# Two hyperbolic graph convolutions, then an edge-MLP message layer averaged per node

A Trainium2 kernel in raw Bass, and a series of changes to it. Each change is traced through the code, then its result is given.

The kernel applies two graph layers to 3125 nodes and 103125 edges, then an edge network whose messages are summed per node and divided by the node's edge count plus one. Edges are taken in 51 groups of 2048. Where runtime flags read by `in_order` allow it, one-hot matmuls sum each group into a 72-column window of `aggTw` or `RT`; otherwise `any_order` gathers rows and scans every window. Tensor writes PSUM, Vector and Scalar evacuate it and do the elementwise work, Pool gathers and clears, and Sync moves tables and results by DMA. All ordering between engines is by explicit semaphores, with `folded_ps`, `ht_set` and `rows_ps` ordering the step between layers and `fin_ps` and `fin_set` the final product and its stores.

## The inputs

The reference program's inputs, by name, type and shape:

~~~text
x: float32 [3125, 64]
src: int32 [103125]
dst: int32 [103125]
edge_weight: float32 [103125]
L0_gnn_W0: float32 [64, 64]
L0_gnn_b0: float32 [64]
L0_gnn_W1: float32 [64, 64]
L0_gnn_b1: float32 [64]
L1_gnn_W1: float32 [128, 128]
L1_gnn_b1: float32 [128]
L1_gnn_W2: float32 [128, 64]
L1_gnn_b2: float32 [64]
~~~

## The kernel

This version passes the check below. Parts that the changes do not touch are left out, as marked.

~~~python
import math
import concourse.bass as bass
from concourse import mybir
from contextlib import ExitStack
N = 3125
F = 64
HID = 128
E = 103125
PN = 125
NB = N // PN
TE = 128
GT = 16
GE = GT * TE
NG = -(-E // GE)
PAIRS = (NG - 1) // 2
AHEAD = 2
TILES = (NG + AHEAD) * GT
LAST = -(-(E - (NG - 1) * GE) // TE)
NS = 128
FIELDS = 5
CB = 7
EB = 26
DB = EB // 2
TURNS, TAIL = divmod(NG, 2)
CHUNKS = [range(b, min(b + CB, NB)) for b in range(0, NB, CB)]
W = 72
HW = W // 2
HR = 3 * HW
NV = -(-N // W)
NW = N + W
SECOND = 6
PRIMED = 2
QUADS = [range(b, min(b + 4, NB)) for b in range(0, NB, 4)]
EIGHTS = [range(b, min(b + 8, NB)) for b in range(0, NB, 8)]
OWN = 2048.0
assert OWN >= GE
MIN_NORM = 1e-15
MAXNORM = 1.0 - 0.004
ATANH_MAXNORM = math.atanh(MAXNORM)
ARENA = 30928
ARTANH = [1.0 / k for k in (13, 11, 9, 7, 5, 3)]
SMALL = 0.3
def gnn_kernel(nc, x, src_t, dst_t, w_t, w0T, b0, w1T, b1, W1, eb1, W2, eb2, out):
    f32, bf16, i32 = mybir.dt.float32, mybir.dt.bfloat16, mybir.dt.int32
    ALU = mybir.AluOpType
    ACT = mybir.ActivationFunctionType
    X = mybir.AxisListType.X
    ctx = ExitStack()
    with ctx:
        def sb(name, shape, dt=f32):
            return ctx.enter_context(nc.sbuf_tensor(name, shape, dt))
        def sem(name):
            return ctx.enter_context(nc.semaphore(name))
        xt_d = nc.dram_tensor("xt_table", (N, F), f32, kind="Internal").ap()
        p_d = nc.dram_tensor("p_table", (N, HID), f32, kind="Internal").ap()
        qf_d = nc.dram_tensor("q_full", (N, HID), f32, kind="Internal").ap()
        slot_d = nc.dram_tensor("slot_rows", (NG + AHEAD, 2 * EB * NS), bf16, kind="Internal").ap()
        a_d = nc.dram_tensor("adjacency", (NG, 128, NB * W), f32, kind="Internal").ap()
        q_d = nc.dram_tensor("q_table", (NW, 3 * HID), bf16, kind="Internal").ap()
# ... lines 60 to 63 left out
        A = sb("A", [PN, NB, F])
# ... lines 65 to 67 left out
        B = Bw[0:PN, :].rearrange("p (b f) -> p b f", b=NB)
        C = Cw[0:PN, :].rearrange("p (b f) -> p b f", b=NB)
        HT = HTw[0:F + 1, 0:NB * PN].rearrange("f (b p) -> f b p", b=NB)
        aggTw = sb("aggTw", [128, NW])
        RT = sb("RT", [HID, NW])
# ... lines 73 to 80 left out
        ZQ = sb("ZQ", [W, 3 * HID], bf16)
# ... lines 82 to 113 left out
        def carve(words, dt=f32, parts=128):
            at[0] += words
            assert at[0] <= ARENA, at[0]
            view = arena[0:parts, at[0] - words:at[0]]
            return view if dt == f32 else view.bitcast(dt)
        BK = [carve(GT * DB, bf16).rearrange("p (t b) -> p t b", b=EB) for _ in range(2)]
        S1 = [carve(GT * NS // 2, bf16).rearrange("p (s t) -> p s t", t=GT) for _ in range(2)]
        GF = [carve(GT * FIELDS * DB, bf16).rearrange("p (t f b) -> p t f b", f=FIELDS, b=EB)
              for _ in range(2)]
        OS = [carve(NB * 64, bf16).rearrange("p (b n) -> p b n", b=NB) for _ in range(2)]
        OD = carve(NB * HW, bf16).rearrange("p (b w) -> p b w", w=W)
        WD = [carve(3 * NB * HW, bf16).rearrange("p (c b w) -> p c b w", c=3, w=W) for _ in range(2)]
        AB = [carve(NB * W).rearrange("p (b w) -> p b w", w=W) for _ in range(2)]
        ABS = AB + [arena[:, i * NB * W:(i + 1) * NB * W].rearrange("p (b w) -> p b w", w=W)
                    for i in range(SECOND - 2)]
        offb = [carve(GT, bf16).rearrange("p (t d) -> p t d", d=2) for _ in range(2)]
        OC = [carve(GT * W // 2, bf16).rearrange("p (t w) -> p t w", w=W) for _ in range(2)]
# ... lines 131 to 137 left out
        PQ = carve(NB * HID)[0:PN].rearrange("p (b h) -> p b h", h=HID)
        P3 = carve(NB * 3 * HID // 2, bf16, PN).rearrange("p (b c h) -> p b c h", c=3, h=HID)
        GP = [carve(GT * HID).rearrange("p (t h) -> p t h", h=HID) for _ in range(2)]
# ... lines 141 to 156 left out
        RQ = carve(NB * HID, parts=PN).rearrange("p (b h) -> p b h", h=HID)
        assert at[0] <= end - NB * HID
        at[0] = end - NB * HID
        QF = carve(NB * HID, parts=PN).rearrange("p (b h) -> p b h", h=HID)
        RP = QF
        G = GP[0][:, 0:GT // 2, :].rearrange("p t (a f) -> p (t a) f", a=2)
        M = H0.rearrange("p t h -> p (t h)")[:, 0:GT * (F + 1)].rearrange("p (t f) -> p t f", t=GT)
# ... lines 164 to 167 left out
        PS = ctx.enter_context(nc.psum_tensor("PS", [128, 4096], f32))
        MU = PS[0:PN, 0:NB * F].rearrange("p (b f) -> p b f", b=NB)
        def bank(n):
            return PS[:, 512 * n:512 * n + 512]
# ... lines 172 to 184 left out
        FOLDS = [(c, min(500, N - c)) for c in range(0, N, 500)]
# ... lines 186 to 209 left out
        def counts(name, n=1):
            made = [sem(f"{name}{i}") for i in range(n)]
            loop_sems.extend(made)
            return made if n > 1 else made[0]
        def nth(i):
            return i + 1 + PRIMED
# ... lines 216 to 241 left out
        def groups(eng, body):
            body(0, 0, 0)
            with eng.Fori(0, PAIRS) as j:
                body(2 * j + 1, 1, j)
                body(2 * j + 2, 0, j + 1)
        def turns(eng, body):
            body(0, 0)
            body(1, 1)
            with eng.Fori(1, TURNS) as j:
                body(2 * j, 0)
                body(2 * j + 1, 1)
            if TAIL:
                body(NG - 1, 0)
        def is_last(g):
            return isinstance(g, int) and g == NG - 1
        def from_third(g):
            return not (isinstance(g, int) and g < 2)
# ... lines 259 to 267 left out
        def window(eng, group):
            return eng.value_load(tabi[0:1, bass.ds(group, 1)], min_val=0, max_val=N - 1)
        def in_order(eng, stage):
            eng.wait_ge(table_set if stage == 0 else ranks_checked, 1)
            return eng.value_load(oki[0:1, stage:stage + 1], min_val=0, max_val=1)
        @block.sync
        def _(sp):
# ... lines 275 to 284 left out
            sp.dma_start(W1b[F:F + 1, :], eb1.partition_broadcast(1)).then_inc(weights_in, 16)
            sp.dma_start(W2_sb[:, :], W2[:, :]).then_inc(weights_in, 16)
            sp.wait_ge(consts_set, 15)
            sp.dma_start(q_d[N:NW, :], ZQ[:, :]).then_inc(q_tail, 16)
# ... lines 289 to 297 left out
            def store_rows(g, k):
                sp.wait_ge(row_set, nth(g))
                last = slot_d[bass.ds(g, 1), :]
                sp.dma_start(last.rearrange("g (b s) -> (g b) s", s=NS), slot_row[k][:, :])\
                    .then_inc(row_stored, 16)
            def load_blocks(g, k, n, c):
                if not (isinstance(g, int) and g < SECOND):
                    sp.wait_ge(applied2, nth(g - SECOND))
                sp.dma_start(ABS[k].rearrange("p b w -> p (b w)"),
                             a_d[bass.ds(g, 1), :, :].rearrange("g p w -> (g p) w")).then_inc(a_in[k], 16)
            def any_indices(i):
                with sp.Fori(0, NG) as g:
                    sp.wait_ge(any_rows[i], nth(g - 1))
                    sp.dma_start(idx[0][:, :], src_t[:, bass.ds(g * GT, GT)]).then_inc(any_idx[i], 16)
            def store_table(l):
                sp.wait_ge(xt_set, l + 1)
                sp.dma_start(xt_d.rearrange("(p b) f -> p b f", b=NB), A[:, :, :]).then_inc(xt_stored, 16)
# ... lines 315 to 328 left out
            def by_sixteens(dest, source):
                return [(dest[ps], source[ps]) for ps in (slice(0, 112), slice(112, PN))]
            def load_rows(g):
                row = slot_d[bass.ds(g, 1), :].rearrange("g s -> (g s)")
                sp.wait_ge(s_source_set, nth(g - 1))
                sp.dma_start(src_bc, row[0:NB * NS].partition_broadcast(128)).then_inc(bc_in, 16)
                sp.wait_ge(s_spread_set, nth(g - 1))
                sp.dma_start(dst_bc, row[EB * NS:(EB + NB) * NS].partition_broadcast(112)).then_inc(bc_in, 16)
            sp.wait_ge(norm_in, 3)
            with sp.If(fast == 1):
# ... lines 339 to 348 left out
            def load_q(dest, base, done):
                for part in range(3):
                    sp.dma_start(dest[HW * part:HW * part + HW, :, :],
                                 q_d[bass.ds(base, W), HID * part:HID * part + HID]
                                 .rearrange("(a n) h -> n a h", a=2)).then_inc(done, 16)
            def load_window(g, k):
                if from_third(g):
                    sp.wait_ge(s_t_done, nth(len(QUADS) * (g - 1) - 1))
                load_q(qs[k], window(sp, g), qs_in[k])
            def load_next(g, k):
                if not is_last(g):
                    load_rows(g + 1)
                    load_window(g + 1, 1 - k)
            with sp.If(fast == 1):
                sp.wait_ge(q3_set, len(QUADS))
                for d, s in by_sixteens(q_d[0:N, :].rearrange("(p b) f -> p (b f)", b=NB),
                                        Q3.rearrange("p b c f -> p (b c f)")):
                    sp.dma_start(d, s).then_inc(q_stored, 16)
                sp.wait_ge(q_stored, 32)
                sp.wait_ge(q_tail, 16)
                load_window(0, 0)
                turns(sp, load_next)
            for n, b in ((2, slice(0, 16)), (len(EIGHTS), slice(16, NB))):
                sp.wait_ge(fin_set, n)
                for d, s in by_sixteens(out.rearrange("(p b) f -> p b f", b=NB)[:, b, :], A[:, b, :]):
                    sp.dma_start(d, s).then_inc(out_stored, 16)
            sp.wait_ge(out_stored, 64)
            sp.wait_ge(q_tail, 16)
        @block.gpsimd
        def _(pool):
            pool.memset(ones[:, :], 1.0).then_inc(consts_set, 1)
            pool.memset(ident[:, :], 0.0).then_inc(consts_set, 1)
            pool.iota(rampi[:, :], [[1, 128]], base=0, channel_multiplier=0).then_inc(consts_set, 1)
# ... lines 382 to 399 left out
            pool.sem_inc(primed, 1)
            pool.memset(aggTw[:, :], 0.0).then_inc(agg_cleared, 1)
            def any_gather(i, table, dest):
                with pool.Fori(0, NG) as g:
# ... lines 404 to 406 left out
                    for t in range(GT):
                        pool.indirect_dma_start(dest[:, t, :], None, table[:, :],
                                                bass.IndirectOffsetOnAxis(ap=idx[0][:, t:t + 1], axis=0))\
                            .then_inc(any_gathered[i], 16)
                    if i == 2:
                        pool.wait_ge(any_qidx[i], nth(g))
                        pool.sem_inc(begun, 1)
                        for t in range(GT):
                            pool.indirect_dma_start(GP[1][:, t, :], None, qf_d[:, :],
                                                    bass.IndirectOffsetOnAxis(ap=idx[1][:, t:t + 1], axis=0))\
                                .then_inc(any_gathered_q[i], 16)
            fast = in_order(pool, 1)
            for l in range(2):
                if l == 1:
                    with pool.If(fast == 1):
                        pool.wait_ge(folded_ps, len(FOLDS))
                        pool.wait_ge(rows_ps, 1)
                        pool.memset(degree, 0.0).then_inc(agg_cleared, 1)
                        pool.memset(aggTw[:, :], 0.0).then_inc(agg_cleared, 1)
                with pool.If(fast == 0):
                    pool.wait_ge(xt_stored, 16 * (l + 1))
                    any_gather(l, xt_d, G)
            with pool.If(fast == 0):
                pool.wait_ge(p_stored, 32)
                pool.wait_ge(qf_stored, 16)
                any_gather(2, p_d, GP[0])
        @block.scalar
        def _(sc):
            done = {"asked": 0, "answers": 0, "squares": 0}
            def answer(fn):
                done["asked"] += 1
                done["answers"] += 1
                sc.wait_ge(asked, done["asked"])
                nc.scalar.activation(ans[0:PN, :], arg[0:PN, :], fn).then_inc(answered, 1)
            def answer_tanh():
                answer(ACT.Sqrt)
                sc.wait_ge(answered, done["answers"])
                done["answers"] += 1
                nc.scalar.activation(arg[0:PN, :], ans[0:PN, :], ACT.Tanh).then_inc(answered, 1)
            def square(dst, source):
                done["squares"] += 1
                sc.wait_ge(square_asked, done["squares"])
                nc.scalar.activation(dst, source, ACT.Square).then_inc(square_set, 1)
            def copy_ht(e):
                for c, bs in enumerate(QUADS):
                    sc.wait_ge(ht_ps, len(QUADS) * e + c + 1)
                    ps = bank(c)[0:F, 0:PN * len(bs)].rearrange("f (b p) -> f b p", p=PN)
                    nc.scalar.activation(HT[0:F, bs[0]:bs[-1] + 1, :], ps, ACT.Copy).then_inc(ht_quad, 1)
            def take_slots(g, k):
                sc.wait_ge(slots_done, nth(g))
# ... lines 457 to 470 left out
            def take_rows(g, k):
                sc.wait_ge(row_done, nth(g))
                sc.wait_ge(row_saved, nth(g - 2))
                nc.scalar.activation(slot_row[k][:, :], row_t_ps, ACT.Copy).then_inc(row_set, 1)
# ... lines 475 to 490 left out
            for l in range(2):
                sc.wait_ge(mu_ps, l + 1)
                square(B[:, :, :], MU)
                answer_tanh()
                answer(ACT.Sqrt)
                answer(ACT.Ln)
                if l == 0:
                    fast = in_order(sc, 0)
                    with sc.If(fast == 1):
                        take_slots(0, 0)
                        take_rows(0, 0)
                        groups(sc, evict)
                    fast = in_order(sc, 1)
                if l == 0:
                    for i, (c, n) in enumerate(FOLDS):
                        sc.wait_ge(folded_ps, i + 1)
                        nc.scalar.activation(HT[0:F, :, c // NB:(c + n) // NB],
                                             fold_ps[i][:, 0:n].rearrange("f (p b) -> f b p", b=NB),
                                             ACT.Relu).then_inc(ht_set, 1)
                square(B[:, :, :], sums_ps[l])
                answer(ACT.Sqrt)
                if l == 1:
                    answer_tanh()
            answer(ACT.Sqrt)
            copy_ht(1)
            def quad(table, c):
                return table[:, QUADS[c][0]:QUADS[c][-1] + 1]
            for c in range(len(QUADS)):
# ... lines 519 to 521 left out
                nc.scalar.activation(quad(P3, c)[:, :, 0, :], quad(PQ, c), ACT.Copy).then_inc(p_first, 1)
            with sc.If(fast == 0):
                for c in range(len(QUADS)):
                    sc.wait_ge(q_ps, c + 1)
# ... lines 526 to 557 left out
        def _(ve):
# ... lines 559 to 561 left out
            def link(ins):
                n_vec[0] += 1
                ins.then_inc(vec, 1)
                ve.wait_ge(vec, n_vec[0])
            def post(expr):
                n_ask[0] += 1
                expr.then_inc(asked, 1)
            def take():
                n_answer[0] += 1
                ve.wait_ge(answered, n_answer[0])
            def ask(expr):
                post(expr)
                take()
            def ask_square():
                n_square[0] += 1
                ve.sem_inc(square_asked, 1)
            def squares_ready():
                ve.wait_ge(square_set, n_square[0])
            P_ = slice(0, PN)
            def row(i):
                return rows[P_, i, :]
            a_, s_ = arg[P_, :], ans[P_, :]
            SS, S, NX, ATN, T, Q_, Z, T1, T2, T3, AC, BC = range(12)
            def tt(o, i, j, op):
                link(ve.tensor_tensor(o, i, j, op))
            def ts(o, i, c1, op1, c2=None, op2=ALU.bypass):
                link(ve.tensor_scalar(o, i, c1, c2, op1, op2))
            def clamp_scale(o, ss):
                ask(ve.tensor_scalar(a_, ss, MIN_NORM, None, ALU.max))
                link(ve.reciprocal(row(T1), s_))
                ts(o, row(T1), ATANH_MAXNORM, ALU.mult, 1.0, ALU.min)
# ... lines 593 to 598 left out
            def wide(r):
                return r.unsqueeze(2).broadcast_to([PN, NB, F])
# ... lines 601 to 609 left out
            def linear(l):
# ... lines 611 to 660 left out
                ve.tensor_tensor(A[:, :, :], A[:, :, :], C[:, :, :], ALU.add).then_inc(xt_set, 1)
            ve.memset(HT[F:F + 1, :, :], 1.0).then_inc(consts_set, 1)
            ve.memset(ZQ[:, :], 0.0).then_inc(consts_set, 1)
            ve.wait_ge(edges_in, 48)
# ... lines 665 to 679 left out
            def twice(table):
                return table.unsqueeze(2).broadcast_to([128, TILES, 2])
# ... lines 682 to 704 left out
            link(ve.scalar_tensor_tensor(u[3], offT[:, :], 0.0, u[2], ALU.is_ge, ALU.mult))
            ve.tensor_reduce(flag[:, 0:1], u[3], X, ALU.add).then_inc(norm_in, 1)
            ve.wait_ge(base_ps, 2)
            link(ve.tensor_scalar(flag[:, 1:2], PS[:, 3072:3073], float(E), None, ALU.is_equal))
# ... lines 709 to 729 left out
            def pairs(ap, n):
                return ap.rearrange("p (n d) -> p n d", d=2).unsqueeze(1).broadcast_to([128, n, ap.shape[1] // 2, 2])
            def bucket_edges(g, k):
                ve.wait_ge(prefix_done, nth(g - 2))
                ve.wait_ge(field_set, nth(g - 2))
                nc.vector.tensor_tensor(BK[k].rearrange("p t (b d) -> p t b d", d=2), pairs(rampb[:, 0:EB], GT),
                                        bktT[:, bass.ds(g * GT, GT), :].unsqueeze(2).broadcast_to([128, GT, DB, 2]),
                                        ALU.is_equal).then_inc(bucket_set, 1)
            def edge_fields(g, k):
                ve.wait_ge(bucket_set, nth(g))
# ... lines 740 to 745 left out
            def rank_edges(g):
                ve.wait_ge(prefix_done, nth(g))
                with nc.allow_low_precision(reason="a rank below 256 is exact"):
                    nc.vector.tensor_reduce(rankT[:, bass.ds(g * GT, GT)], prefix_ps, X, ALU.max).then_inc(rank_set, 1)
            def rank_onehots(g, k):
                ve.wait_ge(slots_done, nth(g - 2))
                ve.wait_ge(rank_set, nth(g))
                nc.vector.tensor_tensor(S1[k], slot_of,
                                        rankT[:, bass.ds(g * GT, GT)].unsqueeze(1).broadcast_to([128, NS, GT]),
                                        ALU.is_equal).then_inc(slot1_set, 1)
            def slot_destinations(g, k):
                ve.wait_ge(slots_set, nth(g))
                ve.wait_ge(third_set, nth(3 * g - 1))
                nc.vector.tensor_tensor(OD.rearrange("p b (w d) -> p b w d", d=2), pairs(ramp1b[:, :], NB),
                                        slots[k][:, 1, 0:NB, :].unsqueeze(2).broadcast_to([128, NB, HW, 2]),
                                        ALU.is_equal).then_inc(dst1_set, 1)
            def slot_sources(g, k):
                ve.wait_ge(blocks_done[-1], nth(g - 2))
                nc.vector.tensor_tensor(OS[k].rearrange("p b (n d) -> p b n d", d=2), pairs(rampb[:, :], NB),
                                        slots[k][:, 0, 0:NB, :].unsqueeze(2).broadcast_to([128, NB, 64, 2]),
                                        ALU.is_equal)
# ... lines 767 to 774 left out
            def add_sums(g):
# ... lines 776 to 779 left out
                nc.vector.tensor_tensor(win, win, agg_ps, ALU.add).then_inc(added, 1)
            def ask_ranks():
                ve.tensor_reduce(flag[:, 2:3], rankT, X, ALU.max).then_inc(ranks_max, 1)
                ve.wait_ge(ranks_max, 1)
                ve.tensor_scalar(flag[:, 3:4], flag[:, 2:3], float(NS - 1), None, ALU.is_le).then_inc(ranks_set, 1)
            def first_layer():
                def body(g, k):
                    rank_edges(g + 1)
                    bucket_edges(g + 2, k)
                    edge_fields(g + 1, 1 - k)
                    rank_onehots(g + 1, 1 - k)
                    slot_destinations(g, k)
                    slot_sources(g, k)
                    slot_weights(g, k)
                    if not (isinstance(g, int) and g < 2):
                        add_sums(g - 2)
                bucket_edges(0, 0)
                bucket_edges(1, 1)
                rank_edges(0)
                edge_fields(0, 0)
                rank_onehots(0, 0)
                for g in range(3):
                    body(g, g % 2)
                with ve.Fori(0, PAIRS - 1) as j:
                    body(2 * j + 3, 1)
                    body(2 * j + 4, 0)
                ve.wait_ge(rank_set, nth(NG))
                ask_ranks()
                add_sums(NG - 2)
                add_sums(NG - 1)
                ve.wait_ge(added, nth(NG - 1))
                ve.wait_ge(prefix_done, nth(NG - 1 + AHEAD))
                ve.wait_ge(slots_done, nth(NG))
            def second_layer():
                def body(g, _, n, k):
                    ve.wait_ge(cone_set, nth(g - 2))
                    nc.vector.tensor_copy(offb[k], offT[:, bass.ds(g * GT, GT)].unsqueeze(2)
                                          .broadcast_to([128, GT, 2])).then_inc(cdloc_set, 1)
                    ve.wait_ge(cdloc_set, nth(g))
                    ve.wait_ge(counted, nth(g - 2))
                    shape = [128, GT, HW, 2]
                    nc.vector.tensor_tensor(OC[k].rearrange("p t (w d) -> p t w d", d=2),
                                            rampb[:, 0:W].rearrange("p (w d) -> p w d", d=2).unsqueeze(1)
                                            .broadcast_to(shape),
                                            offb[k].unsqueeze(2).broadcast_to(shape),
                                            ALU.is_equal).then_inc(cone_set, 1)
                    base = window(ve, g)
                    ve.wait_ge(applied2, nth(g))
                    ve.wait_ge(added2, 2 * g + PRIMED)
                    win = aggTw[:, bass.ds(base, W)]
                    nc.vector.tensor_tensor(win, win, agg2_ps[k], ALU.add).then_inc(added2, 1)
                    ve.wait_ge(counted, nth(g))
                    win = degree[:, bass.ds(base, W)]
                    nc.vector.tensor_tensor(win, win, cnt_ps, ALU.add).then_inc(added2, 1)
                second_groups(ve, body)
                ve.wait_ge(added2, 2 * NG + PRIMED)
            def any_order(i):
                dest = RT if i == 2 else aggTw[0:F, :]
                source = any_ps if i == 2 else any_ps[0:F, :]
                if i < 2:
                    if i == 0:
                        ve.wait_ge(agg_cleared, 1)
                    else:
                        ve.wait_ge(folded_ps, len(FOLDS))
                    ve.memset(aggTw[:, :], 0.0).then_inc(any_cleared, 1)
                    ve.memset(degree, 0.0).then_inc(any_cleared, 1)
                    ve.memset(M[:, :, F:F + 1], 1.0).then_inc(any_cleared, 1)
                    ve.wait_ge(any_cleared, 3 * (i + 1))
                with ve.Fori(0, NG) as g:
                    cols = bass.ds(g * GT, GT)
                    if i == 2:
                        ve.wait_ge(any_rows[i], nth(g - 1))
                        nc.vector.tensor_scalar(idx[1][:, :], dstT[:, cols], 0.0, None, ALU.max)\
                            .then_inc(any_qidx[i], 1)
                        ve.wait_ge(any_gathered_q[i], 16 * GT * (g + 1))
                    ve.wait_ge(any_gathered[i], 16 * GT * (g + 1))
                    ve.wait_ge(any_sum[i], NV * g + PRIMED)
                    if i == 2:
                        nc.vector.tensor_tensor(GP[0], GP[0], GP[1], ALU.add).then_inc(any_dloc[i], 1)
                        ve.wait_ge(any_dloc[i], (NV + 1) * g + 1 + PRIMED)
                        nc.vector.tensor_scalar(H0, GP[0], 0.0, None, ALU.max).then_inc(any_rows[i], 1)
                    else:
                        nc.vector.tensor_tensor(M[:, :, 0:F], G, wT[:, cols].unsqueeze(2)
                                                .broadcast_to([128, GT, F]), ALU.mult).then_inc(any_rows[i], 1)
                    with ve.Fori(0, NV) as v:
                        n = g * NV + v
                        ve.wait_ge(any_onehot[i], nth(n - 1))
                        nc.vector.tensor_scalar(dloc[0][:, :], dstT[:, cols], vtab[:, bass.ds(v, 1)], None,
                                                ALU.subtract).then_inc(any_dloc[i], 1)
                        ve.wait_ge(any_dloc[i], nth(n + (g + 1 if i == 2 else 0)))
                        ve.wait_ge(any_sum[i], nth(n - 1))
                        for t in range(GT):
                            last = nc.vector.tensor_scalar(O0[:, t, :], ramp[:, 0:W], dloc[0][:, t:t + 1],
                                                           None, ALU.is_equal)
                        last.then_inc(any_onehot[i], 1)
                        ve.wait_ge(any_sum[i], nth(n))
                        ve.wait_ge(any_added[i], nth(n - 1))
                        if i < 2:
                            win = degree[:, bass.ds(v * W, W)]
                            nc.vector.tensor_tensor(win, win, any_ps[F:F + 1, :], ALU.add)
                        win = dest[:, bass.ds(v * W, W)]
                        nc.vector.tensor_tensor(win, win, source, ALU.add).then_inc(any_added[i], 1)
                ve.wait_ge(any_added[i], nth(NG * NV - 1))
            def answer_ranks():
                ve.wait_ge(ranks_ps, 1)
                link(ve.tensor_scalar(flag[:, 4:5], ranks_flag_ps, 128.0, None, ALU.is_equal))
                link(ve.tensor_scalar(flag[:, 4:5], flag[:, 4:5], flag[:, 1:2], None, ALU.mult))
                ve.tensor_copy(oki[0:1, 1:2], flag[0:1, 4:5]).then_inc(ranks_checked, 1)
            def act_scales(l):
                ve.sem_inc(sums_set, 1)
                ve.wait_ge(rows_ps, l + 1)
                ask_square()
                squares_ready()
                link(ve.tensor_reduce(row(Q_), B[:, :, :], X, ALU.add))
                clamp_scale(row(S), row(Q_))
                if l == 1:
                    link(ve.scalar_tensor_tensor(C[:, :, :], sums_ps[l], 0.0, B[:, :, :], ALU.is_gt, ALU.mult))
                    link(ve.tensor_reduce(row(SS), C[:, :, :], X, ALU.add))
                    tt(row(T), row(S), row(S), ALU.mult)
                    tt(row(SS), row(SS), row(T), ALU.mult)
                    tanh_scale(row(T), row(NX), row(SS))
                    tt(row(S), row(S), row(T), ALU.mult)
            for l in range(2):
                linear(l)
                if l == 0:
                    fast = in_order(ve, 0)
                    with ve.If(fast == 1):
                        ve.wait_ge(xt_set, 1)
                        ve.wait_ge(agg_cleared, 1)
                        first_layer()
                    with ve.If(fast == 0):
                        ask_ranks()
                    answer_ranks()
                    fast = in_order(ve, 1)
                else:
                    with ve.If(fast == 1):
                        ve.wait_ge(xt_set, 2)
                        ve.wait_ge(agg_cleared, 3)
                        second_layer()
                with ve.If(fast == 0):
                    any_order(l)
                act_scales(l)
            link(ve.scalar_tensor_tensor(A[:, :, :], sums_ps[1], 0.0, wide(row(S)), ALU.max, ALU.mult))
            tt(x_sb[:, :, :], x_sb[:, :, :], A[:, :, :], ALU.add)
            layer_norm(A[:, :, :], x_sb[:, :, :])
            ve.sem_inc(norm_in, 1)
            ve.wait_ge(counts_ps, 1)
            link(ve.tensor_copy(row(Z), PS[0:PN, 3584:3584 + NB]))
            ts(row(Z), row(Z), 1.0, ALU.add, 1.0, ALU.max)
            link(ve.reciprocal(row(Z), row(Z)))
            tt(x_sb[:, :, :], x_sb[:, :, :], b2b[P_, :].unsqueeze(1).broadcast_to([PN, NB, F]), ALU.add)
            link(ve.memset(RT[:, N:NW], 0.0))
            def quad(table, c):
                return table[:, QUADS[c][0]:QUADS[c][-1] + 1]
# ... lines 934 to 954 left out
            def spread_onehots(g, k):
# ... lines 956 to 958 left out
                nc.vector.tensor_scalar(OTs[k].rearrange("p b s -> p (b s)"), src_bc[0:PN, :], colp[0:PN, :], None,
                                        ALU.is_equal).then_inc(s_source_set, 1)
                for a in range(2):
                    last = nc.vector.tensor_scalar(OTd[k][a].rearrange("p b s -> p (b s)"), dst_bc[0:HR, :],
                                                   halfp[0:HR, 2 + a:3 + a], None, ALU.is_equal)
                last.then_inc(s_spread_set, 1)
            def sum_onehots(g, k):
                ve.wait_ge(s_sum_done, nth(g - 2))
                nc.vector.tensor_tensor(Os[k], ramp[:, 1:1 + W].unsqueeze(1).broadcast_to([128, NB, W]),
                                        slot_dst[:, bass.ds(g, 1), :].rearrange("p g b -> p (g b)")
                                        .unsqueeze(2).broadcast_to([128, NB, W]),
                                        ALU.is_equal).then_inc(s_onehot_set, 1)
            def add_messages(g):
                base = window(ve, g)
# ... lines 973 to 976 left out
            def add_step(g, k):
                if from_third(g):
                    add_messages(g - 2)
                if not is_last(g):
                    spread_onehots(g + 1, 1 - k)
                    sum_onehots(g + 1, 1 - k)
            with ve.If(fast == 1):
                spread_onehots(0, 0)
                sum_onehots(0, 0)
                ve.wait_ge(self_set, 1)
                ve.wait_ge(q_stored, 32)
                turns(ve, add_step)
                add_messages(NG - 2)
                add_messages(NG - 1)
                ve.wait_ge(rt_added, nth(NG - 1))
            with ve.If(fast == 0):
                any_order(2)
            ve.sem_inc(fin_ps, 1)
            for c, bs in enumerate(EIGHTS):
                b = slice(bs[0], bs[-1] + 1)
                ve.wait_ge(fin_ps, c + 2)
                tt(A[:, b, :], MU[:, b, :], wide(row(Z))[:, b, :], ALU.mult)
                ve.tensor_tensor(A[:, b, :], A[:, b, :], x_sb[:, b, :], ALU.add).then_inc(fin_set, 1)
        @block.tensor
        def _(pe):
            mm = nc.tensor.matmul
            pe.wait_ge(primed, 1)
            node_halves = (slice(0, F), slice(F, PN))
            def transposes():
                for c, bs in enumerate(QUADS):
                    for i, b in enumerate(bs):
                        last = nc.tensor.transpose(bank(c)[0:F, PN * i:PN * i + PN], A[:, b, :], ident[0:PN, 0:PN])
                    last.then_inc(ht_ps, 1)
            def product(weights, by_quad):
                for c, bs in enumerate(QUADS):
                    if by_quad:
                        pe.wait_ge(ht_quad, c + 1)
                    for b in bs:
                        for ps in node_halves:
                            last = mm(MU[ps, b, :], HT[0:F, b, ps], weights, start=True, stop=True)
                return last
# ... lines 1018 to 1020 left out
            mm(PS[:, 3584:3584 + NG + AHEAD], ones[0:1, :], dstT[0:1, :].rearrange("p (g t) -> p g t", t=GT)[:, :, 0],
               start=True, stop=True).then_inc(base_ps, 1)
            pe.wait_ge(norm_in, 1)
            mm(PS[:, 3072:3073], ones[:, :], flag[:, 0:1], start=True, stop=True).then_inc(base_ps, 1)
            pe.wait_ge(norm_in, 2)
            pe.wait_ge(table_set, 1)
            transposes()
            pe.wait_ge(weights_in, 16 * 9)
            product(w0_sb[:, :], True).then_inc(mu_ps, 1)
            def prefix(g, k):
                pe.wait_ge(bucket_set, nth(g))
                pe.wait_ge(rank_set, nth(g - 1))
                mm(prefix_ps, before[:, :], BK[k], start=True, stop=False)
                mm(prefix_ps, minus, onesb[0:1, 0:EB].unsqueeze(1).broadcast_to([1, GT, EB]), start=False, stop=False)
# ... lines 1035 to 1038 left out
            def fill_slots(g, k):
# ... lines 1040 to 1044 left out
                last.then_inc(slots_done, 1)
            def blocks(g, k):
                pe.wait_ge(onehots_set, nth(g))
                for c, bs in enumerate(CHUNKS):
# ... lines 1049 to 1056 left out
            def slot_rows(g, k):
                pe.wait_ge(slots_set, nth(g))
                pe.wait_ge(row_set, nth(g - 1))
                mm(row_t_ps, slots[k][:, 0:2, :, 0].rearrange("p f b -> p (f b)"), identb[:, :], start=True, stop=True)\
                    .then_inc(row_done, 1)
            def apply(done, sums, adjacency):
                for b in range(NB):
                    half = slice(F * (b % 2), F * (b % 2) + F)
                    last = mm(sums[half, :], A[:, b, :], adjacency[0:PN, b, :], start=(b < 2), stop=(b >= NB - 2))
                last.then_inc(done, 1)
            def first_apply(g, k):
                pe.wait_ge(blocks_set[-1], nth(g))
                pe.wait_ge(added, nth(g - 1))
                apply(applied, agg_ps, AB[k])
            def sum_flags():
                pe.wait_ge(ranks_set, 1)
                mm(ranks_flag_ps, ones[:, :], flag[:, 3:4], start=True, stop=True).then_inc(ranks_ps, 1)
            def first_body(g, k, n):
                prefix(g + 2, k)
# ... lines 1076 to 1090 left out
            def any_order(i):
                with pe.Fori(0, NG) as g:
                    with pe.Fori(0, NV) as v:
                        n = g * NV + v
                        pe.wait_ge(any_rows[i], nth(g))
                        pe.wait_ge(any_onehot[i], nth(n))
                        pe.wait_ge(any_added[i], nth(n - 1))
                        for t in range(GT):
                            last = mm(any_ps if i == 2 else any_ps[0:F + 1, :],
                                      H0[:, t, :] if i == 2 else M[:, t, :], O0[:, t, :],
                                      start=(t == 0), stop=(t == GT - 1))
                        last.then_inc(any_sum[i], 1)
            for l in range(2):
                if l == 0:
                    fast = in_order(pe, 0)
                    with pe.If(fast == 1):
                        prefix(0, 0)
                        prefix(1, 1)
                        fill_slots(0, 0)
                        slot_rows(0, 0)
                        pe.wait_ge(xt_set, 1)
                        groups(pe, first_body)
                        sum_flags()
                        first_apply(NG - 1, 0)
                        pe.wait_ge(row_set, nth(NG))
                    with pe.If(fast == 0):
                        sum_flags()
                    fast = in_order(pe, 1)
                else:
                    with pe.If(fast == 1):
                        pe.wait_ge(xt_set, 2)
                        second_groups(pe, second_body)
                with pe.If(fast == 0):
                    any_order(l)
                blocks = aggTw[:, 0:N].rearrange("f (p b) -> f b p", b=NB)
                pe.wait_ge(sums_set, l + 1)
                if l == 0:
                    for i, (c, n) in enumerate(FOLDS):
                        mm(fold_ps[i][:, 0:n], ident2[:, :], aggTw[:, c:c + n], start=True, stop=True)\
                            .then_inc(folded_ps, 1)
                    pe.wait_ge(ht_set, 3)
                for b in range(NB):
                    for ps in node_halves:
                        last = mm(sums_ps[l][ps, b, :], blocks[:, b, ps], ident2[:, :], start=True, stop=True)
                last.then_inc(rows_ps, 1)
                if l == 0:
                    pe.wait_ge(ht_set, len(FOLDS))
                    product(w1_sb[:, :], False).then_inc(mu_ps, 1)
            for b in range(NB):
                last = mm(PS[0:PN, 3584 + b:3585 + b], degree[:, 0:N].rearrange("f (p b) -> f b p", b=NB)[:, b, :],
                          ones[0:1, 0:1], start=True, stop=True)
            last.then_inc(counts_ps, 1)
            pe.wait_ge(norm_in, 3)
            transposes()
            for c, bs in enumerate(QUADS):
                pe.wait_ge(ht_quad, len(QUADS) + c + 1)
                for i, b in enumerate(bs):
                    last = mm(pq_ps[c][:, i, :], HT[0:F, b, :], W1a[:, :], start=True, stop=True)
                last.then_inc(p_ps, 1)
            for c, bs in enumerate(QUADS):
                pe.wait_ge(p_set, c + 1)
                for i, b in enumerate(bs):
                    last = mm(pq_ps[c][:, i, :], HT[:, b, :], W1b[:, :], start=True, stop=True)
                last.then_inc(q_ps, 1)
            for c, bs in enumerate(QUADS):
                pe.wait_ge(q_read, c + 1)
                o = bank(c)[:, 0:PN * len(bs)]
# ... lines 1158 to 1174 left out
            def sum_messages(g, k):
                if not (isinstance(g, int) and g == 0):
                    pe.wait_ge(rt_added, nth(g - 1))
                pe.wait_ge(s_onehot_set, nth(g))
                for q, bs in enumerate(QUADS):
                    pe.wait_ge(s_relu_set, nth(len(QUADS) * g + q))
                    for b in bs:
                        for half in halves:
                            last = mm(rs_ps[half, :], Hs[k][:, b, half], Os[k][:, b, :], start=(b == 0),
                                      stop=(b == NB - 1))
                last.then_inc(s_sum_done, 1)
            def sum_step(g, k):
                if not is_last(g):
                    spread(g + 1, 1 - k)
                sum_messages(g, k)
            with pe.If(fast == 1):
                pe.wait_ge(p3_set, len(QUADS))
                spread(0, 0)
                turns(pe, sum_step)
            with pe.If(fast == 0):
                any_order(2)
            pe.wait_ge(fin_ps, 1)
            for bs in EIGHTS:
                for b in bs:
                    for ps in node_halves:
                        last = mm(MU[ps, b, :], RT[:, 0:N].rearrange("f (p b) -> f b p", b=NB)[:, b, ps], W2_sb[:, :],
                                  start=True, stop=True)
                last.then_inc(fin_ps, 1)
def kernel(**inputs):
    import numpy as np
    import concourse.bacc as bacc
    from concourse.bass_utils import run_bass_kernel_spmd as run
    def tiles(a, fill):
        flat = np.concatenate([np.asarray(a), np.full(TILES * TE - E, fill, np.asarray(a).dtype)])
        return np.ascontiguousarray(flat.reshape(TILES, TE).T)
    given = [
        ("x", inputs["x"]), ("src", tiles(inputs["src"], 0)), ("dst", tiles(inputs["dst"], -1)),
        ("weight", tiles(inputs["edge_weight"], 0)),
        ("w0T", np.asarray(inputs["L0_gnn_W0"]).T), ("b0", inputs["L0_gnn_b0"]),
        ("w1T", np.asarray(inputs["L0_gnn_W1"]).T), ("b1", inputs["L0_gnn_b1"]),
        ("eW1", inputs["L1_gnn_W1"]), ("eb1", inputs["L1_gnn_b1"]),
        ("eW2", inputs["L1_gnn_W2"]), ("eb2", inputs["L1_gnn_b2"]),
    ]
    nc = bacc.Bacc("TRN2", target_bir_lowering=False, num_devices=1)
    arrays, args = {}, []
    for name, a in given:
        a = np.ascontiguousarray(a)
        arrays[f"in_{name}"] = a
        args.append(nc.dram_tensor(f"in_{name}", a.shape, mybir.dt.from_np(a.dtype), kind="ExternalInput").ap())
    args.append(nc.dram_tensor("out", (N, F), mybir.dt.float32, kind="ExternalOutput").ap())
    gnn_kernel(nc, *args)
    r = run(nc, [arrays], core_ids=[0])
    return r.results[0]["out"]
~~~

## The check

Each version is built for the chip and then run in the instruction-level simulator with its race detector on. The run must end, and the outputs must be finite and agree with the reference within bounds. A version can fail by a data race (a PSUM bank conflict among them), a semaphore race, a deadlock, NaN or inf, wrong values, a read of memory that it has not written, or a refusal by the build. The simulator fills memory that was never written with NaN and refuses most reads of bytes that still belong to an earlier tile.

## Change 1, to the kernel above

~~~diff
--- before.py
+++ after.py
@@ -810,6 +810,7 @@
                 ve.wait_ge(added, nth(NG - 1))
                 ve.wait_ge(prefix_done, nth(NG - 1 + AHEAD))
                 ve.wait_ge(slots_done, nth(NG))
+                ve.wait_ge(rank_set, nth(NG))
             def second_layer():
                 def body(g, _, n, k):
                     ve.wait_ge(cone_set, nth(g - 2))
@@ -840,7 +841,7 @@
                     if i == 0:
                         ve.wait_ge(agg_cleared, 1)
                     else:
-                        ve.wait_ge(folded_ps, len(FOLDS))
+                        ve.wait_ge(folded_ps, 1)
                     ve.memset(aggTw[:, :], 0.0).then_inc(any_cleared, 1)
                     ve.memset(degree, 0.0).then_inc(any_cleared, 1)
                     ve.memset(M[:, :, F:F + 1], 1.0).then_inc(any_cleared, 1)
~~~

The change adds a wait on `rank_set` at the end of `first_layer` and lowers the `folded_ps` count that `any_order(1)` awaits before clearing `aggTw` to 1. Two things are to be checked: whether every fold and row-sum matmul has read `aggTw` before Vector's memset overwrites it, and whether `rank_set` reaches `nth(NG)` without needing anything that follows the new wait.

For layer 0 Tensor reads `aggTw` in seven fold matmuls (`FOLDS` steps by 500 through 3125), then in 25 blocks of two row-sum matmuls, the last of which posts `rows_ps`. Vector reaches `any_order(1)` only after `act_scales(0)`, which holds `ve.wait_ge(rows_ps, l + 1)`, a wait for 1. The Trainium skill's TensorE page states that matmuls start and complete in program order. That one increment therefore says that all seven folds and all fifty row-sum matmuls have finished reading. `ve.memset(aggTw[:, :], 0.0)` stands behind it, and `folded_ps` is already 7 there, so awaiting 1 admits nothing earlier.

`rank_edges` runs for group 0, for 1 to 3 in the three unrolled bodies, and for 4 to 51 in the 24 trips of the `Fori`: 52 increments of `rank_set`. `first_layer` already holds `ve.wait_ge(rank_set, nth(NG))` ahead of `ask_ranks()`, with the same target of 54. Vector has passed that line before it reaches the new one, and nothing between the two lowers the semaphore. The new wait is met on arrival and needs nothing that follows it.

Verdict: it passes the check.

Result: the version passed the check.

## Change 2, to the kernel above

~~~diff
--- before.py
+++ after.py
@@ -31,7 +31,6 @@
 SECOND = 6
 PRIMED = 2
 QUADS = [range(b, min(b + 4, NB)) for b in range(0, NB, 4)]
-EIGHTS = [range(b, min(b + 8, NB)) for b in range(0, NB, 8)]
 OWN = 2048.0
 assert OWN >= GE
 MIN_NORM = 1e-15
@@ -368,7 +367,7 @@
                 sp.wait_ge(q_tail, 16)
                 load_window(0, 0)
                 turns(sp, load_next)
-            for n, b in ((2, slice(0, 16)), (len(EIGHTS), slice(16, NB))):
+            for n, b in ((4, slice(0, 16)), (len(QUADS), slice(16, NB))):
                 sp.wait_ge(fin_set, n)
                 for d, s in by_sixteens(out.rearrange("(p b) f -> p b f", b=NB)[:, b, :], A[:, b, :]):
                     sp.dma_start(d, s).then_inc(out_stored, 16)
@@ -992,7 +991,7 @@
             with ve.If(fast == 0):
                 any_order(2)
             ve.sem_inc(fin_ps, 1)
-            for c, bs in enumerate(EIGHTS):
+            for c, bs in enumerate(QUADS):
                 b = slice(bs[0], bs[-1] + 1)
                 ve.wait_ge(fin_ps, c + 2)
                 tt(A[:, b, :], MU[:, b, :], wide(row(Z))[:, b, :], ALU.mult)
@@ -1194,7 +1193,7 @@
             with pe.If(fast == 0):
                 any_order(2)
             pe.wait_ge(fin_ps, 1)
-            for bs in EIGHTS:
+            for bs in QUADS:
                 for b in bs:
                     for ps in node_halves:
                         last = mm(MU[ps, b, :], RT[:, 0:N].rearrange("f (p b) -> f b p", b=NB)[:, b, ps], W2_sb[:, :],
~~~

The change removes `EIGHTS` and runs the final `W2_sb` product, its Vector evacuation and the output store's counts by `QUADS`. Two things are to be checked: whether Tensor's writes to `MU` for one quad stay clear of the PSUM bank from which Vector reads another, and whether `fin_set` at 4 and `len(QUADS)` covers the blocks of `A` that each store sends.

`MU` is `PS[0:PN, 0:NB * F]`, 64 fp32 columns per block, and a PSUM bank holds 512 fp32 columns. A quad of four blocks fills 256 columns, half a bank, so quad 0 (columns 0 to 255) and quad 1 (256 to 511) share bank 0. Tensor waits once, at `pe.wait_ge(fin_ps, 1)`, and then issues all quads without another wait. Vector's own `ve.sem_inc(fin_ps, 1)` and quad 0's increment make 2, which releases `ve.wait_ge(fin_ps, c + 2)` for `c` = 0. Vector then reads blocks 0 to 3 over partitions 0 to 124 while Tensor's matmuls for blocks 4 to 7 write the same bank and the same quadrants.

The Trainium skill's PSUM page says that two engines may not use one bank and quadrant at once, disjoint columns included. No semaphore orders that read against the writes of quad 1.

`fin_set` rises once per quad. Four increments cover blocks 0 to 15, and seven cover all 25, so both stores send finished blocks. The race lies in bank 0 of `MU`.

Verdict: it fails with a data race.

Result: the version failed with a data race.

~~~text
PsumBankConflict: PSUM bank conflict (core 0): DVE READ(PS) and the earlier PE WRITE(PS) both use PSUM bank 0, partitions 0-31, and nothing orders them: the earlier instruction is PE instruction #18258 and engine DVE is only synchronized with PE instructions through #18251. Two engines may not access one 2048-byte PSUM bank within the same 32-partition quadrant at the same time, reads included and whether or not their bytes overlap (here partitions 0-63 on PE and 0-124 on DVE): the bank is one single-ported RAM per partition and the hardware does not arbitrate. On trn2 the NEFF runs to completion and NRT reports TRAINIUM_NC_ERROR_TYPE_PSUM_COLLISION (NRT_EXEC_COMPLETED_WITH_ERR, code 1004), a colliding read can return corrupted data and a colliding Activation or DVE write is mostly dropped; measured for every pairing of a PE write, an Activation read or write and a DVE read or write in one block, clean across quadrants and across banks. Order the two with a semaphore wait, or put them on different banks. (neuron-cc's scheduler fences such pairs, in a pass concourse does not run; Tile serializes the accesses to each PSUM bank.)
[cut]
~~~

## Change 3, to the kernel above

~~~diff
--- before.py
+++ after.py
@@ -419,7 +419,7 @@
             for l in range(2):
                 if l == 1:
                     with pool.If(fast == 1):
-                        pool.wait_ge(folded_ps, len(FOLDS))
+                        pool.wait_ge(folded_ps, 1)
                         pool.wait_ge(rows_ps, 1)
                         pool.memset(degree, 0.0).then_inc(agg_cleared, 1)
                         pool.memset(aggTw[:, :], 0.0).then_inc(agg_cleared, 1)
@@ -502,11 +502,13 @@
                         groups(sc, evict)
                     fast = in_order(sc, 1)
                 if l == 0:
-                    for i, (c, n) in enumerate(FOLDS):
-                        sc.wait_ge(folded_ps, i + 1)
-                        nc.scalar.activation(HT[0:F, :, c // NB:(c + n) // NB],
-                                             fold_ps[i][:, 0:n].rearrange("f (p b) -> f b p", b=NB),
-                                             ACT.Relu).then_inc(ht_set, 1)
+                    sc.wait_ge(folded_ps, 1)
+                    for c in range(0, N, 500):
+                        n = min(500, N - c)
+                        last = nc.scalar.activation(HT[0:F, :, c // NB:(c + n) // NB],
+                                                    fold_ps[c // 500][:, 0:n].rearrange("f (p b) -> f b p", b=NB),
+                                                    ACT.Relu)
+                    last.then_inc(ht_set, 1)
                 square(B[:, :, :], sums_ps[l])
                 answer(ACT.Sqrt)
                 if l == 1:
~~~

The change makes Scalar wait once on `folded_ps`, evacuate all folds and post `ht_set` once, and lowers Pool's `folded_ps` wait to 1. Two things are to be checked: whether `folded_ps` at 1 means that every `fold_ps` region Scalar reads has been written, and whether `ht_set` reaches the counts 3 and `len(FOLDS)` that Tensor awaits.

Tensor's loop over `FOLDS` issues seven matmuls, each ending in `.then_inc(folded_ps, 1)`. A count of 1 therefore says that `fold_ps[0]` is written and says nothing about the other six. Scalar now waits `sc.wait_ge(folded_ps, 1)` once and then reads `fold_ps[0]`, `fold_ps[1]` and so on with no further wait. Its second activation reads 500 columns of `fold_ps[1]` while Tensor's second matmul may still be writing those columns on the same 64 partitions: no wait stands between them. That is a PSUM read unordered against the write that produces its data, in the same bank and quadrants. Pool's lowered wait loses nothing, because `pool.wait_ge(rows_ps, 1)` follows and awaits a matmul issued after every fold.

`ht_set` is posted by `last.then_inc(ht_set, 1)` alone, once. Tensor awaits `pe.wait_ge(ht_set, 3)` and later `len(FOLDS)`, which is 7, so it would also stop there. That wait stands after the last fold in Tensor's stream, whereas the conflict arises at the second fold, so the race on `fold_ps[1]` is met first.

Verdict: it fails with a data race.

Result: the version failed with a data race.

~~~text
PsumBankConflict: PSUM bank conflict (core 0): Activation READ(PS) and the earlier PE WRITE(PS) both use PSUM bank 5, partitions 0-31, and nothing orders them: the earlier instruction is PE instruction #6965 and engine Activation is only synchronized with PE instructions through #6964. Two engines may not access one 2048-byte PSUM bank within the same 32-partition quadrant at the same time, reads included and whether or not their bytes overlap (here partitions 0-63 on PE and 0-63 on Activation): the bank is one single-ported RAM per partition and the hardware does not arbitrate. On trn2 the NEFF runs to completion and NRT reports TRAINIUM_NC_ERROR_TYPE_PSUM_COLLISION (NRT_EXEC_COMPLETED_WITH_ERR, code 1004), a colliding read can return corrupted data and a colliding Activation or DVE write is mostly dropped; measured for every pairing of a PE write, an Activation read or write and a DVE read or write in one block, clean across quadrants and across banks. Order the two with a semaphore wait, or put them on different banks. (neuron-cc's scheduler fences such pairs, in a pass concourse does not run; Tile serializes the accesses to each PSUM bank.)
[cut]
~~~

## Change 4, to the kernel above

~~~diff
--- before.py
+++ after.py
@@ -992,7 +992,7 @@
             with ve.If(fast == 0):
                 any_order(2)
             ve.sem_inc(fin_ps, 1)
-            for c, bs in enumerate(EIGHTS):
+            for c, bs in enumerate(QUADS):
                 b = slice(bs[0], bs[-1] + 1)
                 ve.wait_ge(fin_ps, c + 2)
                 tt(A[:, b, :], MU[:, b, :], wide(row(Z))[:, b, :], ALU.mult)
~~~

The change makes Vector's final loop step over `QUADS` instead of `EIGHTS`, leaving Tensor's product loop and Sync's output stores as they were. Two things are to be checked: whether `fin_set` at 2 means that blocks 0 to 15 of `A` are complete before Sync stores them, and whether `fin_ps` reaches `c + 2` for every pass of the new loop.

Vector posts `fin_set` once per pass, on the second `ve.tensor_tensor` into `A[:, b, :]`. With `QUADS` a pass covers four blocks, so two increments mean that blocks 0 to 7 are complete. Sync still pairs the count 2 with `slice(0, 16)`: after `sp.wait_ge(fin_set, 2)` its DMAs read blocks 0 to 15 of `A`. Blocks 8 to 11 are written by the pass `c` = 2, whose multiply goes into `A[:, 8:12, :]` after `ve.wait_ge(fin_ps, 4)`. Nothing holds Sync back until that pass ends, so the store reads block 8 onwards unordered against Vector's write.

`fin_ps` receives one increment from `ve.sem_inc(fin_ps, 1)` and four from Tensor's loop over `EIGHTS`, five in all. Seven passes await 2 to 8, so the pass `c` = 4, which awaits 6, could never start. Passes 0 to 3 need at most 5 and do run. The unordered store is released after `c` = 1 and conflicts with `c` = 2, two passes before that stop, so the race on `A` is met first.

Verdict: it fails with a data race.

Result: the version failed with a data race.

~~~text
RaceCondition: Single-core race (core 0)
READ(A) without proper synchronization with prior op WRITE(A) which is DVE instruction #1214, but this READ is only synchronized with DVE instructions through #1213. The current op is SDMA packets on HWDGE queue of SP (qSPDynamicHW) engines 0,1,2,3,4,5,6,7,8,9,10,11,12,13,14,15 (#425 on engine 0).
Prior Instruction I-3305 : DVE TensorTensor wait:S[fin_ps]>=4 out=[dt.float32@A_set+512:[[1600, 125], [1, 256]]] in=[dt.float32@PS_set+512:[[4096, 125], [1, 256]], dt.float32@rows_set+158:[[300, 125], [1, 4], [0, 64]]] op=AluOpType.mult  update:S[vec]++1
[cut]
~~~
